# Graph attention with running softmax, then a two-expert feed-forward block

A Trainium2 kernel in raw Bass, and a series of changes to it. Each change is traced through the code, then its result is given.

The kernel sorts edges into groups of `G` = 8 tiles of 128 slots, each pair of tiles serving one node bin, and runs graph attention over the groups with a running maximum that rescales the sums in `acc`. Pool gathers rows from `h_table`, ACT builds `onehot` and the exponentials, PE transposes, looks up and sums in PSUM, and DVE takes maxima, forms scores and adds into `acc`. The main loop is software-pipelined over `R` = 5 buffer slots: a trip works on group `now`, on `near` one ahead, on `far` two ahead, and ACT prepares the group after `far`. Engine crossings are ordered by hand-placed semaphores; in the main loop the awaited values are computed from the group number or the loop index. PSUM bank 6 carries the transposed one-hots, one half of a group at a time, from `turn_onehots` on PE to `copy_onehots` on ACT.

## The inputs

The reference program's inputs, by name, type and shape:

~~~text
x: float32 [6250, 256]
src: int32 [100000]
dst: int32 [100000]
L0_gnn_W: float32 [256, 256]
L0_gnn_a_l: float32 [1, 4, 64]
L0_gnn_a_r: float32 [1, 4, 64]
L0_ffn_Wr: float32 [256, 8]
L0_ffn_br: float32 [8]
L0_ffn_W1: float32 [8, 256, 512]
L0_ffn_b1: float32 [8, 512]
L0_ffn_W2: float32 [8, 512, 256]
L0_ffn_b2: float32 [8, 256]
L0_ffn_gamma: float32 [256]
L0_ffn_beta: float32 [256]
~~~

## The kernel

This version passes the check below. Parts that the changes do not touch are left out, as marked.

~~~python
from contextlib import ExitStack
import concourse.bass as bass
from concourse import mybir
P = 128
F32 = mybir.dt.float32
F16 = mybir.dt.float16
BF16 = mybir.dt.bfloat16
I32 = mybir.dt.int32
U32 = mybir.dt.uint32
U16 = mybir.dt.uint16
ALU = mybir.AluOpType
ACT = mybir.ActivationFunctionType
ACTIVATION = mybir.EngineType.Activation
DVE = mybir.EngineType.DVE
X = mybir.AxisListType.X
XY = mybir.AxisListType.XY
ds = bass.ds
class Count:
    def __init__(self, sem):
        self.sem, self.value = sem, 0
    def add(self, instruction):
        instruction.then_inc(self.sem, 1)
        self.value = self.value + 1
def gat_moe_block(nc, x, src, dst, gat_w, a_l, a_r, w_r, b_r, w_1, b_1, w_2, b_2, gamma, beta, out):
    N, D = x.shape
    E = src.shape[0]
    H, FH = a_l.shape[1], a_l.shape[2]
    NX, FF = w_1.shape[0], w_1.shape[2]
    HD = H * FH
    FW = FH + 1
    HW = H * FW
    SW = HW + 3 * H // 2
    KD = D // P
    NB = -(-N // P)
    TRASH = NB
    BINS = NB + 1 + (NB + 1) % 2
    LAST = N - (NB - 1) * P
    EC = -(-E // P)
    UT = 8
    ECP = -(-EC // UT) * UT
    E_LAST = E - (P - 1) * EC
    PAIRS = (E + NB * (2 * P - 1)) // (2 * P)
    G = 8
    R = 5
    AHEAD = 2
    GROUPS = -(-(-(-2 * PAIRS // G)) // R) * R
    TILES = GROUPS * G
    TPAD = TILES + R * G
    GF = GROUPS + AHEAD
    SC = 3
    EC_POOL = min(E_LAST, ECP * 3 // 7) // (SC * UT) * (SC * UT)
    NPAIRS = TILES // 2
    HALF = TILES // 2
    SHIFT = 11
    LOW = (1 << SHIFT) - 1
    NEG = float(2 ** 80)
    SLOPE = 0.2
    EPS = 1e-5
    TOKENS = N
    CAPACITY = float(-(-TOKENS * 5 // (4 * NX)))
    ROWS = BINS * P
    BB = 5
    CB = 4
    CN = CB * P
    FULL = (NB - 1) // CB
    XB = (FULL + 1) * CB
    assert HD == D == 2 * P and FF == 4 * P and TILES <= 2 * 512 and N < 4 << SHIFT and GF < P and R * G * SW + GF * 5 * H <= XB * D
    h_table = nc.dram_tensor("h_table", (ROWS, SW), F32, kind="Internal").ap()
    slot_table = nc.dram_tensor("slot_table", (P * TILES + 1, 1), I32, kind="Internal").ap()
    bin_table = nc.dram_tensor("bin_table", (P, G // 2), I32, kind="Internal").ap()
    with ExitStack() as ctx:
        def sb(name, shape, dt=F32):
            return ctx.enter_context(nc.sbuf_tensor(name, shape, dt))
        def sem(name):
            return ctx.enter_context(nc.semaphore(name))
        def sems(name, n):
            return [sem(f"{name}{k}") for k in range(n)]
# ... lines 78 to 113 left out
        iota_p16 = sb("iota_p16", [P, P], F16)
        iota_t16 = sb("iota_t16", [P, TILES], F16)
        iota_b = sb("iota_b", [P, BINS + 1])
        iota_pair = sb("iota_pair", [P, G // 2])
# ... lines 118 to 121 left out
        before = sb("before", [P, P])
        ones = sb("ones", [P, P])
        zeros16 = sb("zeros16", [P, HALF], F16)
        l_mask = sb("l_mask", [P, 4, P], BF16)
        l_hr = sb("l_hr", [P, 4, H, P], BF16)
        quarter = sb("quarter", [P, 4])
        coef = sb("coef", [P, 12])
        slot_s = sb("slot_s", [P, TPAD])
        slot_d = sb("slot_d", [P, TPAD], I32)
        slot_r = sb("slot_r", [P, TPAD, 5], BF16)
        bins_row = sb("bins_row", [1, P * G // 2], I32)
        small = sb("small", [1, 64])
# ... lines 134 to 150 left out
        ONEHOTS = 4
        (oh_tile, oh_a, oh_b) = carve(arena_b, [(F16, [ONEHOTS, TILES]), (F16, [ONEHOTS, P]), (F16, [ONEHOTS, P])])
        n0 = ONEHOTS * (TILES + 2 * P) // 2
        (xh, xh_t, h_out) = carve(arena_b[:, n0:], [(F32, [2, D]), (F32, [2, KD, P]), (F32, [2, HW])])
        n0 += 4 * D + 2 * HW
# ... lines 156 to 159 left out
        n0 += G // 2 * NB + G
        (slot_a, slot_b, slot_t) = carve(arena_b[:, n0:], [(I32, [TILES]), (I32, [TILES]), (F32, [TILES])])
        n0 += 3 * TILES
        (slot_c, bins_all, new_bin) = carve(arena_b[:, n0:], [(I32, [TILES]), (I32, [GF * G // 2]), (F32, [GF * G // 2])])
        (onehot, onehot_t, pack, pack_t) = carve(arena_b, [
            (F32, [R, G, P]), (BF16, [R, G, P]), (BF16, [R, G, 32]), (BF16, [R, 2, P])])
        (rows, begins) = carve(x_sb[:, :, :].rearrange("p b d -> p (b d)"), [(F32, [R, G, SW]), (F32, [GF, H, 5])])
# ... lines 167 to 172 left out
        look = sb("look", [P, R, 4, 2 * H])
        scale = sb("scale", [P, R, 4, H])
        look_split = sb("look_split", [P, R, 4, 2 * H, 3], BF16)
        look_rest = sb("look_rest", [P, 2, 4, 2 * H])
# ... lines 177 to 188 left out
        ps = ctx.enter_context(nc.psum_tensor("ps", [P, 8, 512], F32))
# ... lines 190 to 213 left out
        s_binall = sem("s_binall")
        s_oh = sem("s_oh")
        s_mm = sems("s_mm", ONEHOTS)
        s_zero = sem("s_zero")
        s_zeroed = sem("s_zeroed")
        s_linear = sem("s_linear")
        s_stage = sems("s_stage", SC)
        s_scat = sems("s_scat", SC)
        s_slotld = sem("s_slotld")
        s_slots = sem("s_slots")
        s_table = sem("s_table")
        s_clear = sem("s_clear")
        s_target = sem("s_target")
        s_idx = sems("s_idx", R)
        s_turn = sem("s_turn")
        s_gat = sems("s_gat", R)
        s_pack = sem("s_pack")
        s_packp = sem("s_packp")
        s_packt = sem("s_packt")
        s_plane = sems("s_plane", 2)
        s_plfree = sems("s_plfree", 2)
        s_node = sem("s_node")
        s_scale = sem("s_scale")
        s_rescale = sem("s_rescale")
        s_hl = sem("s_hl")
        s_rest = sem("s_rest")
        s_split = sem("s_split")
        s_abs = sem("s_abs")
        s_onehot = sem("s_onehot")
        s_ohp = sem("s_ohp")
        s_oht = sem("s_oht")
# ... lines 245 to 276 left out
        PACK_AT = G * 6 * H
        assert PACK_AT + P <= 512
        LD_EDGES, LD_W, LD_X, LD_SMALL = 4, 4, 2, 4
        N_CONST = 10
        block = ctx.enter_context(nc.Block())
        def bins_of(engine, g):
            _, bins = nc.values_load_multi_w_load_instructions(
                bins_row[0:1, ds(g * (G // 2), G // 2)], engines=[engine], min_val=0, max_val=TRASH,
                skip_runtime_bounds_check_because="a pair's bin is a count of at most TRASH comparisons that hold")
            return bins
        def after(i, r, n):
            return i + (r + n) // R, (r + n) % R, i * R + r + n
        @block.sync
        def _(sp):
# ... lines 291 to 308 left out
            sp.wait_ge(s_zero, 1)
            table_rows = slot_table[1:P * TILES + 1, :].rearrange("(p t) o -> p (t o)", p=P)
            sp.dma_start(table_rows, slot_d[:, 0:TILES]).then_inc(s_zeroed, 16)
            with sp.Fori(0, BINS // 2) as i:
                for u in range(2):
# ... lines 314 to 320 left out
            for r in range(SC):
                sp.wait_ge(s_scat[r], EC_POOL // SC * 16)
            sp.dma_start(slot_c, table_rows).then_inc(s_slotld, 16)
            sp.wait_ge(s_hr3, 1)
            with nc.allow_non_contiguous_dma(reason="24 bytes a row, behind h"):
# ... lines 326 to 349 left out
        def _(pool):
            iota = dict(allow_small_or_imprecise_dtypes=True)
            pool.iota(iota_1[:, :], pattern=[[1, P]], base=1, channel_multiplier=0, **iota).then_inc(s_const, 1)
            pool.iota(iota_p16[:, :], pattern=[[1, P]], base=0, channel_multiplier=0, **iota).then_inc(s_const, 1)
            pool.iota(iota_t16[:, :], pattern=[[1, TILES]], base=1, channel_multiplier=0, **iota).then_inc(s_const, 1)
            pool.iota(iota_b[:, :], pattern=[[1, BINS + 1]], base=0, channel_multiplier=0, **iota).then_inc(s_const, 1)
            pool.iota(iota_pair[:, :], pattern=[[1, G // 2]], base=0, channel_multiplier=G // 2, **iota).then_inc(s_const, 1)
            pool.iota(part_i[:, :], pattern=[[1, 1]], base=0, channel_multiplier=1).then_inc(s_const, 1)
            pool.memset(ones[:, :], 1.0).then_inc(s_const, 1)
            pool.memset(ident[:, :], 0.0).then_inc(s_const, 1)
            pool.wait_ge(s_const, 8)
            pool.affine_select(out=ident[:, :], in_=ident[:, :], compare_op=ALU.not_equal, fill=1.0, base=0,
                               pattern=[[-1, P]], channel_multiplier=1).then_inc(s_const, 1)
            pool.affine_select(out=before[:, :], in_=ones[:, :], compare_op=ALU.is_gt, fill=0.0, base=0,
                               pattern=[[1, P]], channel_multiplier=-1).then_inc(s_const, 1)
            pool.wait_ge(s_zeroed, 16)
            with pool.Fori(0, EC_POOL // (SC * UT)) as i:
                for r in range(SC):
                    pool.wait_ge(s_stage[r], i + 1)
                    pool.sem_inc(s_turn, 1)
                    for t in range(UT):
                        pool.indirect_dma_start(out=slot_table, out_offset=bass.IndirectOffsetOnAxis(ap=stage_at[:, r, t:t + 1], axis=0),
# ... lines 372 to 379 left out
            def split_look(i, r, g):
                v, part = look[:, r, :, :], look_split[:, r, :, :, :]
                pool.wait_ge(s_node, g + 1)
                pool.tensor_tensor(part[:, :, :, 0], v, zero_col[:, :, :], ALU.add).then_inc(s_rest, 1)
                pool.wait_ge(s_rest, g * 4 + 1)
                pool.tensor_tensor(look_rest[:, 0, :, :], v, part[:, :, :, 0], ALU.subtract).then_inc(s_rest, 1)
                pool.wait_ge(s_rest, g * 4 + 2)
                pool.tensor_tensor(part[:, :, :, 1], look_rest[:, 0, :, :], zero_col[:, :, :], ALU.add).then_inc(s_rest, 1)
                pool.wait_ge(s_rest, g * 4 + 3)
                pool.tensor_tensor(look_rest[:, 1, :, :], look_rest[:, 0, :, :], part[:, :, :, 1], ALU.subtract).then_inc(s_rest, 1)
                pool.wait_ge(s_rest, g * 4 + 4)
                pool.tensor_tensor(part[:, :, :, 2], look_rest[:, 1, :, :], zero_col[:, :, :], ALU.add).then_inc(s_split, 1)
            def gather(i, r, g, first=False):
                pool.wait_ge(s_idx[r], i + 1)
                if not first:
                    pool.wait_ge(s_add[1], (g - R) * 2 + 2)
                pool.sem_inc(s_turn, 1)
                for t in range(G):
                    pool.indirect_dma_start(out=rows[:, r, t, :], out_offset=None, in_=h_table,
                                            in_offset=bass.IndirectOffsetOnAxis(ap=idx[:, r, t:t + 1], axis=0)
                                            ).then_inc(s_gat[r], 16)
            for r in range(R):
                gather(0, r, r, first=True)
            for r in range(AHEAD):
                split_look(0, r, r)
            with pool.Fori(0, GROUPS // R - 1) as i:
                for r in range(R):
                    split_look(*after(i, r, AHEAD))
                    gather(*after(i, r, R))
            for r in range(R):
                split_look(*after(GROUPS // R - 1, r, AHEAD))
                if r <= AHEAD:
                    gather(*after(GROUPS // R - 1, r, R))
            def power(c, u, n):
                pool.wait_ge(s_y, c + 1)
                pool.tensor_tensor(r2[:, u, 0:n], ve2[:, u, 0:n], half_col[:, 0:n], ALU.pow).then_inc(s_pow, 1)
# ... lines 416 to 420 left out
        def _(act):
# ... lines 422 to 424 left out
            def normalise(b, u):
                act.activation(xh[:, u, :], x_sb[:, ds(b, 1), :].rearrange("p o d -> p (o d)"), ACT.Identity,
                               scale=rstd[:, ds(b, 1)], bias=nmr[:, ds(b, 1)]).then_inc(s_xh, 1)
            normalise(0, 0)
            with act.Fori(0, BINS // 2) as i:
# ... lines 430 to 435 left out
                    act.wait_ge(s_hst[u], i * 16)
                    act.activation(h_out[:, u, :], ps[:, 6 + u, 0:HW], ACT.Copy).then_inc(s_hcopy, 1)
                    act.activation(hr[:, ds(b, 1), :].rearrange("p o h -> p (o h)"),
                                   ps[:, 6 + u, 0:HW].rearrange("p (h f) -> p h f", h=H)[:, :, FH], ACT.Copy).then_inc(s_hcopy, 1)
                    act.activation(hl[:, ds(b, 1), :].rearrange("p o h -> p (o h)"), ps[:, 6 + u, HW:HW + H], ACT.Copy).then_inc(s_hcopy, 1)
            act.wait_ge(s_linear, 1)
            with act.Fori(0, EC_POOL // (SC * UT)) as i:
                for r in range(SC):
                    at = (i * SC + r) * UT
                    act.wait_ge(s_scat[r], i * 16 * UT)
                    act.activation(stage_at[:, r, :], linear[:, ds(at, UT)], ACT.Copy)
                    act.activation(stage_code[:, r, :], code_c[:, ds(at, UT)], ACT.Copy).then_inc(s_stage[r], 1)
            act.wait_ge(s_target, 1)
            def place_targets(i, r, g):
                act.activation(idx[:, r, :], slot_d[:, ds(g * G, G)], ACT.Copy).then_inc(s_idx[r], 1)
            def one_hots(i, r, g, k):
                for t in range(4 * k, 4 * k + 4):
                    act.activation(onehot[:, r, t, :], iota_1[:, :], ACT.Abs, scale=-1.0, bias=slot_s[:, ds(g * G + t, 1)]).then_inc(s_abs, 1)
                act.wait_ge(s_abs, g * G + 4 * k + 4)
                half = onehot[:, r, 4 * k:4 * k + 4, :].rearrange("p t n -> p (t n)")
                act.activation(half, half, ACT.Relu, scale=-1.0, bias=ones[:, 0:1]).then_inc(s_onehot, 1)
            def pairs_hl(i, r, g):
                for q, b in enumerate(bins_of(ACTIVATION, g)):
                    act.activation(look[:, r, q, 0:H], hl[:, ds(b, 1), :].rearrange("p o h -> p (o h)"), ACT.Copy).then_inc(s_hl, 1)
            def pack_rows(i, r, g):
                act.wait_ge(s_gat[r], (i + 1) * 16 * G)
                act.activation(pack[:, r, :, 0:5], slot_r[:, ds(g * G, G), :], ACT.Copy)
                act.activation(pack[:, r, :, 5:5 + 3 * H], rows[:, r, :, HW:SW].bitcast(BF16), ACT.Copy).then_inc(s_pack, 1)
            def copy_pack(i, r, g):
                act.wait_ge(s_packp, g + 1)
                act.activation(pack_t[:, r, :, :].rearrange("p k n -> p (k n)"), ps[:, 7, PACK_AT:PACK_AT + P].bitcast(BF16),
                               ACT.Copy).then_inc(s_packt, 1)
            def copy_onehots(i, r, g, k):
                act.wait_ge(s_ohp, g * 2 + k + 1)
                act.activation(onehot_t[:, r, 4 * k:4 * k + 4, :].rearrange("p k n -> p (k n)"), ps[:, 6, :], ACT.Copy).then_inc(s_oht, 1)
            def scales(i, r, g):
                act.wait_ge(s_node, g + 1)
                act.activation(scale[:, r, :, :], scale[:, r, :, :], ACT.Exp).then_inc(s_scale, 1)
            def rescale(i, r, g, q, b):
                act.wait_ge(s_scale, g + 1)
                if q == 0:
                    act.wait_ge(s_add[1], g * 2)
                else:
                    act.wait_ge(s_add[(q - 1) % 2], g * 2 + (q - 1) // 2 + 1)
                for h in range(H):
                    part = acc[:, ds(b, 1), h * FW:(h + 1) * FW].rearrange("p o n -> p (o n)")
                    last = act.activation(part, part, ACT.Identity, scale=scale[:, r, q, h:h + 1])
                last.then_inc(s_rescale, 1)
            def weights(i, r, g):
                act.wait_ge(s_arg, g + 1)
                act.activation(rows[:, r, :, 0:HW].rearrange("p t (h f) -> p t h f", h=H)[:, :, :, FH], z[:, r, :, 0:H],
                               ACT.Exp).then_inc(s_wgt, 1)
            for r in range(R):
                place_targets(0, r, r)
            act.wait_ge(s_table, 1)
            act.wait_ge(s_binld, 16)
            for r in range(AHEAD):
                pairs_hl(0, r, r)
            for r in range(AHEAD + 1):
                for k in range(2):
                    one_hots(0, r, r, k)
            for r in range(AHEAD + 1):
                pack_rows(0, r, r)
                copy_pack(0, r, r)
            for r in range(AHEAD):
                for k in range(2):
                    copy_onehots(0, r, r, k)
            scales(0, 0, 0)
            weights(0, 0, 0)
            act.wait_ge(s_clear, 1)
            with act.Fori(0, GROUPS // R) as i:
                for r in range(R):
                    now = after(i, r, 0)
                    bins = bins_of(ACTIVATION, now[2])
                    rescale(*now, 0, bins[0])
                    scales(*after(i, r, 1))
                    pairs_hl(*after(i, r, AHEAD))
                    place_targets(*after(i, r, R))
                    copy_onehots(*after(i, r, AHEAD), 0)
                    one_hots(*after(i, r, AHEAD + 1), 0)
                    pack_rows(*after(i, r, AHEAD + 1))
                    weights(*after(i, r, 1))
                    rescale(*now, 1, bins[1])
                    copy_onehots(*after(i, r, AHEAD), 1)
                    rescale(*now, 2, bins[2])
                    copy_pack(*after(i, r, AHEAD + 1))
                    rescale(*now, 3, bins[3])
                    one_hots(*after(i, r, AHEAD + 1), 1)
            act.wait_ge(s_x1, 1)
            act.activation(rstd[:, :], rstd[:, :], ACT.Sqrt).then_inc(s_std, 1)
            act.wait_ge(s_rt, 1)
            act.activation(logit[0:1, NX:2 * NX], logit[0:1, NX:2 * NX], ACT.Exp).then_inc(s_rte, 1)
            act.wait_ge(s_rt, 2)
            act.activation(logit[0:1, 3 * NX:4 * NX], logit[0:1, 3 * NX:4 * NX], ACT.Exp).then_inc(s_rte, 1)
            act.wait_ge(s_rt, 3)
            act.activation(small[0:1, 10:11], small[0:1, 10:11], ACT.Exp).then_inc(s_rte, 1)
            act.wait_ge(s_exp, 8 * 16)
            def transposes_out(c, n):
                act.wait_ge(s_utp, c + 1)
                act.wait_ge(s_m1, c * 8)
                for k in range(KD):
                    act.activation(u_t[:, k, 0:n * P], ps[:, k, 0:n * P], ACT.Copy).then_inc(s_ut, 1)
            def gelus(c, u, n):
                for f in range(8):
                    act.wait_ge(s_m1, c * 8 + f + 1)
                    act.activation(act_t[:, u, f, 0:n * P], ps[:, 2 + f % 2, 0:n * P], ACT.Gelu,
                                   bias=b1_sb[:, f // 4, f % 4:f % 4 + 1]).then_inc(s_act, 1)
            transposes_out(0, CB)
            with act.Fori(0, FULL // 2) as i:
# ... lines 545 to 550 left out
        def _(pe):
            pe.wait_ge(s_const, N_CONST)
            pe.wait_ge(s_cnt, BINS)
            pe.matmul(ps[:, 4, 0:BINS], before[:, :], count, start=True, stop=True)
            pe.matmul(ps[:, 5, 0:BINS], ones[:, :], count, start=True, stop=True).then_inc(s_base, 1)
            pe.wait_ge(s_norm, 2)
            with pe.Fori(0, BINS // 2) as i:
# ... lines 558 to 568 left out
            def onto(k, lhs, rhs, **flags):
                return pe.matmul(ps[:, k, 0:HALF], lhs, rhs, skip_group_check=True, **flags)
# ... lines 571 to 583 left out
            last.then_inc(s_slots, 1)
            pe.wait_ge(s_table, 1)
            def turn_pack(i, r, g):
                pe.wait_ge(s_pack, g + 1)
                pe.wait_ge(s_packt, g)
                for k in range(2):
                    at = PACK_AT + k * P // 2
                    last = pe.transpose(ps[:, 7, at:at + P // 2].bitcast(BF16),
                                        pack[:, r, 4 * k:4 * k + 4, :].rearrange("p t n -> p (t n)"), ident_b[:, :])
                last.then_inc(s_packp, 1)
            def plane(i, r, g, q):
                w = q % 2
                if q == 0:
                    pe.wait_ge(s_packt, g + 1)
                pe.wait_ge(s_plfree[w], g * 2 + q // 2)
                for t in (2 * q, 2 * q + 1):
                    moving = pack_t[:, r, t // 4, :]
                    to = ps[:, 2 * w + t % 2, :].rearrange("p (h n) -> p h n", h=H)
                    pe.matmul(to, l_mask[:, t % 4, :], moving.rearrange("p (o n) -> p o n", o=1).to_broadcast([P, H, P]),
                              start=True, stop=False, skip_group_check=True)
                    for h in range(H):
                        last = pe.matmul(to[:, h, :], l_hr[:, t % 4, h, :], moving, start=False, stop=(h == H - 1),
                                         skip_group_check=True)
                last.then_inc(s_plane[w], 1)
            def turn_onehots(i, r, g, k):
                pe.wait_ge(s_onehot, g * 2 + k + 1)
                pe.wait_ge(s_oht, g * 2 + k)
                for t in range(4):
                    last = pe.transpose(ps[:, 6, t * P:(t + 1) * P], onehot[:, r, 4 * k + t, :], ident[:, :])
                last.then_inc(s_ohp, 1)
            def look_up(i, r, g):
                pe.wait_ge(s_oht, g * 2 + 2)
                pe.wait_ge(s_split, g + 1)
                pe.wait_ge(s_arg, g)
                for t in range(G):
                    last = pe.matmul(ps[:, 7, t * 6 * H:(t + 1) * 6 * H], onehot_t[:, r, t, :],
                                     look_split[:, r, t // 2, :, :].rearrange("p v s -> p (v s)"), start=True, stop=True,
                                     skip_group_check=True)
                last.then_inc(s_look, 1)
            def sum_pair(i, r, g, q):
                w = q % 2
                pe.wait_ge(s_msg, g * (G // 2) + q + 1)
                pe.wait_ge(s_add[w], g * 2 + q // 2)
                for t in (2 * q, 2 * q + 1):
                    last = pe.matmul(ps[:, 4 + w, 0:HW], onehot[:, r, t, :], rows[:, r, t, 0:HW], start=(t % 2 == 0), stop=(t % 2 == 1))
                last.then_inc(s_sum[w], 1)
            for r in range(AHEAD + 1):
                turn_pack(0, r, r)
            for r in range(AHEAD):
                for k in range(2):
                    turn_onehots(0, r, r, k)
            for r in range(AHEAD):
                for q in range(4):
                    plane(0, r, r, q)
            look_up(0, 0, 0)
            with pe.Fori(0, GROUPS // R) as i:
                for r in range(R):
                    now, near, far = after(i, r, 0), after(i, r, 1), after(i, r, AHEAD)
                    plane(*far, 0)
                    plane(*far, 1)
                    look_up(*near)
                    turn_onehots(*far, 0)
                    sum_pair(*now, 0)
                    plane(*far, 2)
                    sum_pair(*now, 1)
                    turn_onehots(*far, 1)
                    plane(*far, 3)
                    sum_pair(*now, 2)
                    turn_pack(*after(i, r, AHEAD + 1))
                    sum_pair(*now, 3)
            pe.wait_ge(s_fill, 6)
            def onto_mean(lhs, b, **flags):
                return pe.matmul(ps[0:1, 0, 0:D], lhs, x_sb[:, ds(b, 1), :].rearrange("p o d -> p (o d)"), skip_group_check=True, **flags)
            onto_mean(ones[:, 0:1], XB - 1, start=True, stop=False)
            with pe.Fori(0, BINS // (2 * BB)) as i:
                for u in range(2):
                    pe.wait_ge(s_u, i * 2 + u + 1)
                    for k in range(BB):
                        last = onto_mean(rstd_now[:, u, k:k + 1], (i * 2 + u) * BB + k, start=False, stop=False)
                    last.then_inc(s_umm[u], 1)
            pe.wait_ge(s_u, BINS // BB + 1)
            onto_mean(ones[:, 0:1], XB - 1, start=False, stop=True)
            pe.matmul(ps[0:1, 1, 0:1], nmr_sum[:, :], ones[:, 0:1], start=True, stop=True).then_inc(s_umm[0], 1)
            pe.wait_ge(s_mean, 1)
            for k in range(KD):
                last = pe.matmul(ps[:, 2, k:k + 1], mean_row[0:1, k * P:(k + 1) * P], ones[0:1, 0:1], start=True, stop=True)
            last.then_inc(s_meanp, 1)
            pe.wait_ge(s_meanc, 1)
# ... lines 672 to 675 left out
            pe.wait_ge(s_choice, 1)
            pe.matmul(ps[:, 4, 0:2], ones[0:1, :], small[0:1, 12:14], start=True, stop=True).then_inc(s_wb, 1)
            def transposes(c, u, n):
                pe.wait_ge(s_ub, c * CB + n)
                pe.wait_ge(s_ut, c * KD)
                for b in range(n):
                    for k in range(KD):
                        last = pe.transpose(ps[:, k, b * P:(b + 1) * P], u_rows[:, u, b, k * P:(k + 1) * P], ident[:, :])
                last.then_inc(s_utp, 1)
            def first_product(c, n):
                pe.wait_ge(s_ut, (c + 1) * KD)
                for f in range(8):
                    pe.wait_ge(s_act, c * 8 + (f - 1 if f else 0)) if f else None
                    for k in range(KD):
                        last = pe.matmul(ps[:, 2 + f % 2, 0:n * P], w1_sb[:, f // 4, k, f % 4 * P:(f % 4 + 1) * P],
                                         u_t[:, k, 0:n * P], start=(k == 0), stop=(k == KD - 1))
                    last.then_inc(s_m1, 1)
            def second_product(c, u, n):
                pe.wait_ge(s_act, (c + 1) * 8)
                pe.wait_ge(s_y, c)
                for b in range(n):
                    for f in range(8):
                        last = pe.matmul(ps[:, 4 + b, 0:D], act_t[:, u, f, b * P:(b + 1) * P], w2_sb[:, f // 4, f % 4, :],
                                         start=(f == 0), stop=(f == 7))
                    last.then_inc(s_m2, 1)
# ... lines 701 to 711 left out
        def _(dve):
            own = Count(s_dve)
            def link(instruction):
                own.add(instruction)
                dve.wait_ge(s_dve, own.value)
# ... lines 717 to 734 left out
            U = BINS // 5
# ... lines 736 to 754 left out
            def moments(i):
                dve.sem_inc(s_go, 1)
                for u in range(BB):
                    own.add(dve.bn_stats(stats[:, u, :], row_of(i * BB + u)))
                dve.wait_ge(s_dve, own.value)
                dve.sem_inc(s_go, 1)
                for u in range(BB):
                    own.add(dve.bn_aggr(mv_one[:, u, :], stats[:, u, :]))
                dve.wait_ge(s_dve, own.value)
                link(dve.tensor_scalar(mv[:, ds(i * BB, BB), :], mv_one[:, :, :], 0.0, None, ALU.add))
            def row_of(b):
                return x_sb[:, ds(b, 1), :].rearrange("p o d -> p (o d)")
# ... lines 767 to 773 left out
            def inverse_std(n_std, s_out):
                link(dve.tensor_scalar(ve, mv[:, :, 1], EPS, None, ALU.add))
                dve.tensor_copy(rstd[:, :], ve).then_inc(s_out, 1)
                dve.wait_ge(s_std, n_std)
                link(dve.reciprocal(nmr[:, :], rstd[:, :]))
                link(dve.tensor_tensor(sq, nmr[:, :], nmr[:, :], ALU.mult))
                link(dve.tensor_tensor(sq, sq, ve, ALU.mult))
                link(dve.tensor_scalar(sq, sq, -0.5, 1.5, ALU.mult, ALU.add))
                link(dve.tensor_tensor(rstd[:, :], nmr[:, :], sq, ALU.mult))
                link(dve.scalar_tensor_tensor(out=nmr[:, :], in0=mv[:, :, 0], scalar=-1.0, in1=rstd[:, :], op0=ALU.mult, op1=ALU.mult))
            inverse_std(1, s_var)
            dve.sem_inc(s_norm, 1)
            dve.wait_ge(s_w, 16 * LD_W)
            prod = tmp_b[:, 0:2 * P // (2 * H), :].rearrange("p a b -> p (a b)").rearrange("p (h f) -> p h f", h=H)
            for k in range(KD):
                w_k = wx[:, k, 0:HW].rearrange("p (h f) -> p h f", h=H)
                for a, to in ((ar_bc, w_k[:, :, FH]), (al_bc, wx[:, k, HW:HW + H])):
                    link(dve.tensor_tensor(prod, w_k[:, :, 0:FH], a[:, :].rearrange("p (h f) -> p h f", h=H), ALU.mult))
                    link(dve.tensor_reduce(to, prod, X, ALU.add))
            dve.sem_inc(s_norm, 1)
            link(dve.memset(pos, 0.0))
            link(dve.tensor_scalar(mask[:, 0, :], bin_16, iota_b[:, 0:1], None, ALU.is_equal))
# ... lines 796 to 809 left out
            link(dve.tensor_copy(place_of, work_i))
            link(dve.scalar_tensor_tensor(out=linear, in0=place_of, scalar=float(TILES), in1=tile_of, op0=ALU.mult, op1=ALU.add))
            dve.sem_inc(s_linear, 1)
            with dve.Fori(0, (ECP - EC_POOL) // UT) as i:
                for t in range(UT):
# ... lines 815 to 817 left out
                    dve.tensor_scalar(oh_a[:, q, :], iota_p16[:, :], place_of[:, ds(j, 1)], code_a[:, ds(j, 1)],
                                      ALU.is_equal, ALU.mult).then_inc(s_oh, 1)
                    dve.tensor_scalar(oh_b[:, q, :], iota_p16[:, :], place_of[:, ds(j, 1)], code_b[:, ds(j, 1)],
                                      ALU.is_equal, ALU.mult).then_inc(s_oh, 1)
                    dve.tensor_scalar(oh_tile[:, q, :], iota_t16[:, :], tile_of[:, ds(j, 1)], None, ALU.is_equal).then_inc(s_oh, 1)
            dve.wait_ge(s_hcopy, 3 * BINS)
            rest_a, rest_b = tmp_a[:, 0:BINS, 0:H], tmp_a[:, 0:BINS, H:2 * H]
            link(dve.tensor_copy(hr_split[:, :, :, 0], hr[:, :, :]))
            link(dve.tensor_tensor(rest_a, hr[:, :, :], hr_split[:, :, :, 0], ALU.subtract))
            link(dve.tensor_copy(hr_split[:, :, :, 1], rest_a))
            link(dve.tensor_tensor(rest_b, rest_a, hr_split[:, :, :, 1], ALU.subtract))
            dve.tensor_copy(hr_split[:, :, :, 2], rest_b).then_inc(s_hr3, 1)
            own.add(dve.memset(slot_s[:, TILES:], 0.0))
            link(dve.memset(slot_r[:, TILES:, :], 0.0))
            dve.wait_ge(s_slots, 1)
            def halves(v):
                return v.rearrange("p (k n) -> p k n", k=2)
            own.add(dve.tensor_copy(halves(slot_a), ps[:, 0:2, 0:HALF]))
            link(dve.tensor_copy(halves(slot_b), ps[:, 2:4, 0:HALF]))
            link(dve.tensor_scalar(slot_d[:, 0:TILES], slot_a, 8, SHIFT, ALU.logical_shift_right, ALU.logical_shift_left))
            link(dve.tensor_tensor(slot_d[:, 0:TILES], slot_d[:, 0:TILES], slot_b, ALU.bitwise_or))
            dve.wait_ge(s_slotld, 16)
            own.add(dve.tensor_tensor(slot_a, slot_a, slot_c, ALU.bitwise_or))
            link(dve.tensor_scalar(slot_b, slot_c, 8, None, ALU.logical_shift_right))
            link(dve.tensor_tensor(slot_d[:, 0:TILES], slot_d[:, 0:TILES], slot_b, ALU.bitwise_or))
            dve.sem_inc(s_target, 1)
            link(dve.tensor_scalar(slot_a, slot_a, 255, None, ALU.bitwise_and))
            link(dve.tensor_copy(slot_s[:, 0:TILES], slot_a))
            link(dve.tensor_tensor(slot_t, slot_s[:, 0:TILES], slot_s[:, 0:TILES], ALU.mult))
            link(dve.tensor_copy(slot_a, slot_t))
            link(dve.tensor_scalar(slot_b, slot_a, P - 1, None, ALU.bitwise_and))
            own.add(dve.memset(slot_r[:, :, 0:2], 1.0))
            own.add(dve.tensor_copy(slot_r[:, 0:TILES, 2], slot_s[:, 0:TILES]))
            own.add(dve.tensor_copy(slot_r[:, 0:TILES, 4], slot_b))
            link(dve.tensor_tensor(slot_r[:, 0:TILES, 3], slot_t, slot_b, ALU.subtract))
            link(dve.tensor_scalar(slot_a[:, 0:1], part_i[:, :], 5, None, ALU.logical_shift_right))
            link(dve.tensor_copy(part_k[:, :], slot_a[:, 0:1]))
            link(dve.tensor_scalar(quarter[:, :], iota_b[:, 0:4], part_k[:, :], None, ALU.is_equal))
            link(dve.tensor_scalar(part_i[:, :], part_i[:, :], 31, None, ALU.bitwise_and))
# ... lines 857 to 859 left out
            link(dve.tensor_tensor(coef[:, 3:4], coef[:, 3:4], coef[:, 4:5], ALU.add))
            sq_n, lo_n, lo_i = slot_t[:, 0:P], slot_t[:, P:2 * P], slot_a[:, 0:P]
            link(dve.tensor_tensor(sq_n, iota_1[:, :], iota_1[:, :], ALU.mult))
            link(dve.tensor_copy(lo_i, sq_n))
# ... lines 864 to 871 left out
            for h in range(H):
# ... lines 873 to 875 left out
                for k in range(4):
                    own.add(dve.tensor_scalar(l_hr[:, k, h, :], ones[:, :], coef[:, 7:8], quarter[:, k:k + 1], ALU.mult, ALU.mult))
                dve.wait_ge(s_dve, own.value)
            link(dve.tensor_copy(ident_b[:, :], ident[:, :]))
# ... lines 880 to 887 left out
            link(dve.memset(pack, 0.0))
            dve.sem_inc(s_table, 1)
            dve.wait_ge(s_binld, 16)
            def largest_of(i, r, g, q):
                w = q % 2
                dve.wait_ge(s_plane[w], g * 2 + q // 2 + 1)
                dve.tensor_reduce(largest[:, r, :, q + 1], ps[:, 2 * w:2 * w + 2, :].rearrange("p t (h n) -> p h t n", h=H),
                                  XY, ALU.max).then_inc(s_plfree[w], 1)
            def maxima(i, r, g):
# ... lines 897 to 909 left out
                link(dve.scalar_tensor_tensor(out=so_far_m[:, :, :], in0=so_far_m[:, :, :], scalar=SLOPE, in1=so_far_m[:, :, :],
                                              op0=ALU.mult, op1=ALU.max))
                dve.tensor_tensor(scale[:, r, :, :], so_far_m[:, :, :], look[:, r, :, H:2 * H], ALU.subtract).then_inc(s_node, 1)
                dve.wait_ge(s_node, g + 1)
            STEPS = 7 + 3
            def scores(i, r, g):
                dve.wait_ge(s_look, g + 1)
                dve.tensor_reduce(z[:, r, :, :], ps[:, 7, 0:G * 6 * H].rearrange("p (t v s) -> p t v s", t=G, s=3), X, ALU.add).then_inc(s_found, 1)
                dve.wait_ge(s_found, g + 1)
                v = z[:, r, :, 0:H]
                link(dve.tensor_tensor(v, v, rows[:, r, :, 0:HW].rearrange("p t (h f) -> p t h f", h=H)[:, :, :, FH], ALU.add))
                link(dve.scalar_tensor_tensor(out=v, in0=v, scalar=SLOPE, in1=v, op0=ALU.mult, op1=ALU.max))
                link(dve.tensor_tensor(v, v, z[:, r, :, H:2 * H], ALU.subtract))
                dve.tensor_scalar(v, v, 0.0, None, ALU.min).then_inc(s_arg, 1)
            def weigh(i, r, g, q):
                v = rows[:, r, 2 * q:2 * q + 2, 0:HW].rearrange("p t (h f) -> p t h f", h=H)
                dve.tensor_tensor(v[:, :, :, 0:FH], v[:, :, :, 0:FH], v[:, :, :, FH:FW].to_broadcast([P, 2, H, FH]), ALU.mult).then_inc(s_msg, 1)
            def add_up(i, r, g, q, b):
                w = q % 2
                dve.wait_ge(s_sum[w], g * 2 + q // 2 + 1)
                dve.wait_ge(s_rescale, g * 4 + q + 1)
                where = acc[:, ds(b, 1), :].rearrange("p o n -> p (o n)")
                step = dve.tensor_tensor(where, where, ps[:, 4 + w, 0:HW], ALU.add)
                step.then_inc(s_add[w], 1)
                dve.wait_ge(s_add[w], g * 2 + q // 2 + 1)
            for r in range(AHEAD):
                for q in range(4):
                    largest_of(0, r, r, q)
# ... lines 938 to 941 left out
            with dve.Fori(0, GROUPS // R) as i:
                for r in range(R):
                    now, near, far = after(i, r, 0), after(i, r, 1), after(i, r, AHEAD)
                    own.value = (i * R + r) * STEPS + start
                    largest_of(*far, 0)
                    dve.wait_ge(s_wgt, now[2] + 1)
                    weigh(*now, 0)
                    largest_of(*far, 1)
                    weigh(*now, 1)
                    bins = bins_of(DVE, now[2])
                    scores(*near)
                    weigh(*now, 2)
                    add_up(*now, 0, bins[0])
                    largest_of(*far, 2)
                    weigh(*now, 3)
                    add_up(*now, 1, bins[1])
                    largest_of(*far, 3)
                    add_up(*now, 2, bins[2])
# ... lines 960 to 971 left out
            def first_half(lo, hi, start):
                with dve.Fori(lo, hi) as i:
                    own.value = (i - lo) * (2 * BB + 3) + start
                    v = acc_h[:, ds(i * BB, BB), :, 0:FH]
                    w = tmp_b[:, ds(i * BB, BB), 0:H].rearrange("p b (h o) -> p b h o", o=1)
                    link(dve.tensor_tensor(v, v, w.to_broadcast([P, BB, H, FH]), ALU.mult))
                    batch = x_sb[:, ds(i * BB, BB), :].rearrange("p b (h f) -> p b h f", h=H)
                    link(dve.tensor_tensor(batch, batch, v, ALU.add))
                    moments(i)
                own.value = start + (hi - lo) * (2 * BB + 3)
# ... lines 982 to 1000 left out
            def row(k):
                return logit[0:1, k * NX:(k + 1) * NX]
            def one(k):
                return small[0:1, k:k + 1]
# ... lines 1005 to 1045 left out
            def rows_in(c, u, n):
                for b in range(n):
                    w = c * CB + b
                    dve.tensor_scalar(u_rows[:, u, b, :], row_of(w), rstd[:, ds(w, 1)], nmr[:, ds(w, 1)], ALU.mult, ALU.add).then_inc(s_ub, 1)
            def sums(c, u, n):
                for b in range(n):
                    v = y[:, u, b, :]
                    dve.wait_ge(s_m2, c * CB + b + 1)
                    link(dve.tensor_tensor(v, ps[:, 4 + b, 0:D], u_rows[:, u, b, :], ALU.add))
                    link(dve.tensor_tensor(v, v, b2_bc[:, 0, :], ALU.add))
                    link(dve.bn_stats(stats[:, b, :], v))
                    dve.sem_inc(s_go, 1)
                    link(dve.bn_aggr(mv2[:, u, b, :], stats[:, b, :]))
                dve.tensor_scalar(ve2[:, u, 0:n], mv2[:, u, 0:n, 1], EPS, None, ALU.add).then_inc(s_y, 1)
            def finish(c, u, n):
                dve.wait_ge(s_pow, c + 1)
                link(dve.tensor_tensor(t2[:, u, 0:n], r2[:, u, 0:n], r2[:, u, 0:n], ALU.mult))
                link(dve.tensor_tensor(t2[:, u, 0:n], t2[:, u, 0:n], ve2[:, u, 0:n], ALU.mult))
                link(dve.tensor_scalar(t2[:, u, 0:n], t2[:, u, 0:n], -0.5, 1.5, ALU.mult, ALU.add))
                link(dve.tensor_tensor(r2[:, u, 0:n], r2[:, u, 0:n], t2[:, u, 0:n], ALU.mult))
                for b in range(n):
                    v = y[:, u, b, :]
                    link(dve.tensor_scalar(v, v, mv2[:, u, b, 0:1], r2[:, u, b:b + 1], ALU.subtract, ALU.mult))
                    link(dve.tensor_tensor(v, v, gamma_bc[:, :], ALU.mult))
                    link(dve.tensor_tensor(v, v, beta_bc[:, :], ALU.add))
                    dve.tensor_tensor(v, v, row_of(c * CB + b), ALU.add).then_inc(s_out, 1)
# ... lines 1072 to 1086 left out
_INS = ['x', 'src', 'dst', 'L0_gnn_W', 'L0_gnn_a_l', 'L0_gnn_a_r', 'L0_ffn_Wr', 'L0_ffn_br', 'L0_ffn_W1', 'L0_ffn_b1',
        'L0_ffn_W2', 'L0_ffn_b2', 'L0_ffn_gamma', 'L0_ffn_beta']
def kernel(**inputs):
# ... lines 1090 to 1095 left out
    for name in _INS:
        a = _np.ascontiguousarray(inputs[name])
        arrays[f"in_{name}_dram"] = a
        args.append(nc.dram_tensor(f"in_{name}_dram", a.shape, _mybir.dt.from_np(a.dtype), kind="ExternalInput").ap())
    shape = inputs["x"].shape
    args.append(nc.dram_tensor("out_0_dram", shape, _mybir.dt.float32, kind="ExternalOutput").ap())
# ... lines 1102 to 1105 left out
~~~

## The check

Each version is built for the chip and then run in the instruction-level simulator with its race detector on. The run must end, and the outputs must be finite and agree with the reference within bounds. A version can fail by a data race (a PSUM bank conflict among them), a semaphore race, a deadlock, NaN or inf, wrong values, a read of memory that it has not written, or a refusal by the build. The simulator fills memory that was never written with NaN and refuses most reads of bytes that still belong to an earlier tile.

## Change 1, to the kernel above

~~~diff
--- before.py
+++ after.py
@@ -223,7 +223,6 @@
         s_slots = sem("s_slots")
         s_table = sem("s_table")
         s_clear = sem("s_clear")
-        s_target = sem("s_target")
         s_idx = sems("s_idx", R)
         s_turn = sem("s_turn")
         s_gat = sems("s_gat", R)
@@ -445,15 +444,15 @@
                     act.wait_ge(s_scat[r], i * 16 * UT)
                     act.activation(stage_at[:, r, :], linear[:, ds(at, UT)], ACT.Copy)
                     act.activation(stage_code[:, r, :], code_c[:, ds(at, UT)], ACT.Copy).then_inc(s_stage[r], 1)
-            act.wait_ge(s_target, 1)
+            act.wait_ge(s_table, 1)
             def place_targets(i, r, g):
                 act.activation(idx[:, r, :], slot_d[:, ds(g * G, G)], ACT.Copy).then_inc(s_idx[r], 1)
-            def one_hots(i, r, g, k):
-                for t in range(4 * k, 4 * k + 4):
+            def one_hots(i, r, g):
+                for t in range(G):
                     act.activation(onehot[:, r, t, :], iota_1[:, :], ACT.Abs, scale=-1.0, bias=slot_s[:, ds(g * G + t, 1)]).then_inc(s_abs, 1)
-                act.wait_ge(s_abs, g * G + 4 * k + 4)
-                half = onehot[:, r, 4 * k:4 * k + 4, :].rearrange("p t n -> p (t n)")
-                act.activation(half, half, ACT.Relu, scale=-1.0, bias=ones[:, 0:1]).then_inc(s_onehot, 1)
+                act.wait_ge(s_abs, (g + 1) * G)
+                act.activation(onehot[:, r, :, :].rearrange("p t n -> p (t n)"), onehot[:, r, :, :].rearrange("p t n -> p (t n)"),
+                               ACT.Relu, scale=-1.0, bias=ones[:, 0:1]).then_inc(s_onehot, 1)
             def pairs_hl(i, r, g):
                 for q, b in enumerate(bins_of(ACTIVATION, g)):
                     act.activation(look[:, r, q, 0:H], hl[:, ds(b, 1), :].rearrange("p o h -> p (o h)"), ACT.Copy).then_inc(s_hl, 1)
@@ -487,13 +486,11 @@
                                ACT.Exp).then_inc(s_wgt, 1)
             for r in range(R):
                 place_targets(0, r, r)
-            act.wait_ge(s_table, 1)
             act.wait_ge(s_binld, 16)
             for r in range(AHEAD):
                 pairs_hl(0, r, r)
             for r in range(AHEAD + 1):
-                for k in range(2):
-                    one_hots(0, r, r, k)
+                one_hots(0, r, r)
             for r in range(AHEAD + 1):
                 pack_rows(0, r, r)
                 copy_pack(0, r, r)
@@ -511,16 +508,15 @@
                     scales(*after(i, r, 1))
                     pairs_hl(*after(i, r, AHEAD))
                     place_targets(*after(i, r, R))
-                    copy_onehots(*after(i, r, AHEAD), 0)
-                    one_hots(*after(i, r, AHEAD + 1), 0)
+                    one_hots(*after(i, r, AHEAD + 1))
                     pack_rows(*after(i, r, AHEAD + 1))
                     weights(*after(i, r, 1))
                     rescale(*now, 1, bins[1])
+                    copy_onehots(*after(i, r, AHEAD), 0)
+                    rescale(*now, 2, bins[2])
                     copy_onehots(*after(i, r, AHEAD), 1)
-                    rescale(*now, 2, bins[2])
                     copy_pack(*after(i, r, AHEAD + 1))
                     rescale(*now, 3, bins[3])
-                    one_hots(*after(i, r, AHEAD + 1), 1)
             act.wait_ge(s_x1, 1)
             act.activation(rstd[:, :], rstd[:, :], ACT.Sqrt).then_inc(s_std, 1)
             act.wait_ge(s_rt, 1)
@@ -606,7 +602,7 @@
                                          skip_group_check=True)
                 last.then_inc(s_plane[w], 1)
             def turn_onehots(i, r, g, k):
-                pe.wait_ge(s_onehot, g * 2 + k + 1)
+                pe.wait_ge(s_onehot, g + 1)
                 pe.wait_ge(s_oht, g * 2 + k)
                 for t in range(4):
                     last = pe.transpose(ps[:, 6, t * P:(t + 1) * P], onehot[:, r, 4 * k + t, :], ident[:, :])
@@ -642,14 +638,14 @@
                     plane(*far, 0)
                     plane(*far, 1)
                     look_up(*near)
-                    turn_onehots(*far, 0)
                     sum_pair(*now, 0)
                     plane(*far, 2)
                     sum_pair(*now, 1)
+                    turn_onehots(*far, 0)
+                    sum_pair(*now, 2)
                     turn_onehots(*far, 1)
+                    turn_pack(*after(i, r, AHEAD + 1))
                     plane(*far, 3)
-                    sum_pair(*now, 2)
-                    turn_pack(*after(i, r, AHEAD + 1))
                     sum_pair(*now, 3)
             pe.wait_ge(s_fill, 6)
             def onto_mean(lhs, b, **flags):
@@ -827,8 +823,8 @@
             link(dve.tensor_copy(hr_split[:, :, :, 1], rest_a))
             link(dve.tensor_tensor(rest_b, rest_a, hr_split[:, :, :, 1], ALU.subtract))
             dve.tensor_copy(hr_split[:, :, :, 2], rest_b).then_inc(s_hr3, 1)
-            own.add(dve.memset(slot_s[:, TILES:], 0.0))
-            link(dve.memset(slot_r[:, TILES:, :], 0.0))
+            own.add(dve.memset(slot_s[:, :], 0.0))
+            link(dve.memset(slot_r[:, :, :], 0.0))
             dve.wait_ge(s_slots, 1)
             def halves(v):
                 return v.rearrange("p (k n) -> p k n", k=2)
@@ -837,10 +833,9 @@
             link(dve.tensor_scalar(slot_d[:, 0:TILES], slot_a, 8, SHIFT, ALU.logical_shift_right, ALU.logical_shift_left))
             link(dve.tensor_tensor(slot_d[:, 0:TILES], slot_d[:, 0:TILES], slot_b, ALU.bitwise_or))
             dve.wait_ge(s_slotld, 16)
-            own.add(dve.tensor_tensor(slot_a, slot_a, slot_c, ALU.bitwise_or))
             link(dve.tensor_scalar(slot_b, slot_c, 8, None, ALU.logical_shift_right))
             link(dve.tensor_tensor(slot_d[:, 0:TILES], slot_d[:, 0:TILES], slot_b, ALU.bitwise_or))
-            dve.sem_inc(s_target, 1)
+            link(dve.tensor_tensor(slot_a, slot_a, slot_c, ALU.bitwise_or))
             link(dve.tensor_scalar(slot_a, slot_a, 255, None, ALU.bitwise_and))
             link(dve.tensor_copy(slot_s[:, 0:TILES], slot_a))
             link(dve.tensor_tensor(slot_t, slot_s[:, 0:TILES], slot_s[:, 0:TILES], ALU.mult))
~~~

The change drops `s_target` so that ACT waits on `s_table` before `place_targets`, merges each group's `one_hots` into one step with one `s_onehot` increment, widens two memsets and reorders the ACT, PE and DVE calls. Two things are to be checked: whether every `turn_onehots` wait on `s_onehot` covers the tiles it reads, and whether the new ACT and PE orders leave no circular wait.

In `one_hots` eight Abs steps raise `s_abs`, `act.wait_ge(s_abs, (g + 1) * G)` waits for all of them, and one Relu over `onehot[:, r, :, :]` adds the only `s_onehot` increment of group `g`. `turn_onehots` waits for `g + 1`, so either half finds all eight tiles done. ACT makes group `far` one trip earlier, and groups 0 to 2 before its loop.

In a trip, `look_up(*near)` and `sum_pair(*now, 0)` need no later call of that trip on ACT. They let DVE pass `scores(*near)` and, with `rescale(*now, 0)`, `add_up(*now, 0)`. That frees `weights` and `rescale(*now, 1, bins[1])`, and gives `sum_pair(*now, 2)` its `s_add[0]`. `turn_onehots(*far, 0)` needs `s_oht` at `far * 2`, reached a trip earlier; its copy then raises the `far * 2 + 1` that half 1 awaits.

`add_up(*now, 1)` frees `rescale(*now, 2, bins[2])` and the second copy. `turn_pack` already has `pack_rows`, and `plane(*far, 3)` needs only `largest_of(*far, 1)`. It feeds `largest_of(*far, 3)`, `add_up(*now, 2)` and `rescale(*now, 3, bins[3])` in turn, so no wait leads back to itself.

Verdict: it passes the check.

Result: the version passed the check.

## Change 2, to the kernel above

~~~diff
--- before.py
+++ after.py
@@ -646,10 +646,11 @@
                     sum_pair(*now, 0)
                     plane(*far, 2)
                     sum_pair(*now, 1)
+                    turn_onehots(*far, 0)
+                    sum_pair(*now, 2)
                     turn_onehots(*far, 1)
+                    turn_pack(*after(i, r, AHEAD + 1))
                     plane(*far, 3)
-                    sum_pair(*now, 2)
-                    turn_pack(*after(i, r, AHEAD + 1))
                     sum_pair(*now, 3)
             pe.wait_ge(s_fill, 6)
             def onto_mean(lhs, b, **flags):
~~~

The change adds a `turn_onehots(*far, 0)` call after `sum_pair(*now, 1)` in the PE loop and moves `turn_onehots(*far, 1)` and `plane(*far, 3)` behind `sum_pair(*now, 2)`, with `turn_pack` now ahead of `plane(*far, 3)`. Two things are to be checked: whether `plane(*far, 3)` still comes early enough for `largest_of(*far, 3)` to proceed, and whether `s_ohp` counts one increment per half that `copy_onehots` takes from `ps[:, 6, :]`.

`plane(*far, 3)` waits for `largest_of(*far, 1)`. Ahead of it on PE, `sum_pair(*now, 2)` needs `weigh(*now, 2)` and `add_up(*now, 0)`, both before `largest_of(*far, 3)` on DVE. `turn_onehots(*far, 1)` and `turn_pack` need a copy and `pack_rows`, both before `rescale(*now, 1, bins[1])` on ACT. That place holds.

Before the loop PE turns both halves of groups 0 and 1, so `s_ohp` is 4. In the first trip `far` is 2: the first call raises it to 5, and `copy_onehots` for half 0 then reads `ps[:, 6, :]`. The added call waits for `s_onehot` at 5 and `s_oht` at 4, both already met by the first. Of the calls between, the `sum_pair` calls wait on `s_msg` 1 and 2 and `plane(*far, 2)` on `largest_of(*far, 0)`; none reaches ACT past `s_wgt` 1, raised by `weights(0, 0, 0)` before ACT's loop.

So PE may write bank 6 during ACT's read, which the Trainium skill (PSUM — Partial Sum Buffer) says is not arbitrated. The added call also raises `s_ohp` to 6, releasing the copy of half 1 over half 0's data, but that copy stands later on ACT.

Verdict: it fails with a data race.

Result: the version failed with a data race.

~~~text
PsumBankConflict: PSUM bank conflict (core 0): PE WRITE(ps) and the earlier Activation READ(ps) both use PSUM bank 6, partitions 0-31, and nothing orders them: the earlier instruction is Activation instruction #405 and engine PE is only synchronized with Activation instructions through #394. Two engines may not access one 2048-byte PSUM bank within the same 32-partition quadrant at the same time, reads included and whether or not their bytes overlap (here partitions 0-127 on Activation and 0-127 on PE): the bank is one single-ported RAM per partition and the hardware does not arbitrate. On trn2 the NEFF runs to completion and NRT reports TRAINIUM_NC_ERROR_TYPE_PSUM_COLLISION (NRT_EXEC_COMPLETED_WITH_ERR, code 1004), a colliding read can return corrupted data and a colliding Activation or DVE write is mostly dropped; measured for every pairing of a PE write, an Activation read or write and a DVE read or write in one block, clean across quadrants and across banks. Order the two with a semaphore wait, or put them on different banks. (neuron-cc's scheduler fences such pairs, in a pass concourse does not run; Tile serializes the accesses to each PSUM bank.)
[cut]
~~~

## Change 3, to the kernel above

~~~diff
--- before.py
+++ after.py
@@ -606,7 +606,7 @@
                                          skip_group_check=True)
                 last.then_inc(s_plane[w], 1)
             def turn_onehots(i, r, g, k):
-                pe.wait_ge(s_onehot, g * 2 + k + 1)
+                pe.wait_ge(s_onehot, g + 1)
                 pe.wait_ge(s_oht, g * 2 + k)
                 for t in range(4):
                     last = pe.transpose(ps[:, 6, t * P:(t + 1) * P], onehot[:, r, 4 * k + t, :], ident[:, :])
~~~

The change lowers the value of `s_onehot` that `turn_onehots` waits for from `g * 2 + k + 1` to `g + 1`, while `one_hots` still increments it once per half. Two things are to be checked: whether `s_onehot` at `g + 1` implies that the Relu over that half of `onehot` is complete, and whether the PE's other waits, such as `s_oht`, order that Relu before the transposes.

`one_hots` adds one `s_onehot` increment per half, so half `k` of group `g` is finished at `g * 2 + k + 1`. The new value equals that only for half 0 of group 0. For half 0 of group 2 it asks for 3, which half 0 of group 1 supplies, while the half being read is increment 5. `s_onehot` alone therefore does not cover the read.

`s_oht` is raised by `copy_onehots` on ACT, the engine that runs the Relu, and the Trainium skill (PSUM — Partial Sum Buffer) gives ScalarE's queue as strict FIFO. Half 0 of `far` waits for `far * 2`, the copy of half 1 of `near`. In the trip before, that copy is `copy_onehots(*after(i, r, AHEAD), 1)`, and `one_hots(*after(i, r, AHEAD + 1), 0)`, which made this half, stands ahead of it.

Half 1 waits for `far * 2 + 1`, the copy of half 0 in the current trip; its own Relu ended the previous trip. For groups 0 to 2 all six Relus precede the first `copy_onehots`. Each transpose thus follows the Relu it reads.

Verdict: it passes the check.

Result: the version passed the check.
